# A change to a kernel

A Trainium2 kernel in raw Bass. Each change is traced through the code before it is run; then its result is given, and at the end why.

## The inputs

The reference program's inputs, by name, type and shape:

~~~text
x: float32 [12500, 128]
src: int32 [200000]
dst: int32 [200000]
edge_attr_9: float32 [200000, 9]
edge_weight: float32 [200000]
L0_gnn_Wq1: float32 [128, 128]
L0_gnn_bq1: float32 [128]
L0_gnn_Wk1: float32 [128, 128]
L0_gnn_bk1: float32 [128]
L0_gnn_Wv1: float32 [128, 128]
L0_gnn_bv1: float32 [128]
L0_gnn_We1: float32 [1, 128]
L0_gnn_Ws1: float32 [128, 128]
L0_gnn_bs1: float32 [128]
L0_gnn_Wq2: float32 [128, 128]
L0_gnn_bq2: float32 [128]
L0_gnn_Wk2: float32 [128, 128]
L0_gnn_bk2: float32 [128]
L0_gnn_Wv2: float32 [128, 128]
L0_gnn_bv2: float32 [128]
L0_gnn_We2: float32 [1, 128]
L0_gnn_Ws2: float32 [128, 128]
L0_gnn_bs2: float32 [128]
L1_gnn_w0: float32 [32, 1, 32]
L1_gnn_w1: float32 [32, 1, 32]
L1_gnn_w2: float32 [32, 1, 32]
L1_gnn_w3: float32 [32, 1, 32]
L1_gnn_w4: float32 [32, 1, 32]
~~~

## The kernel

This version passes the check below. Parts that the changes do not touch are left out, as marked.

~~~python
from contextlib import ExitStack
from math import factorial
import numpy as np
import concourse.bass as bass
from concourse import mybir
ALU = mybir.AluOpType
ACT = mybir.ActivationFunctionType
AX = mybir.AxisListType
F32 = mybir.dt.float32
BF16 = mybir.dt.bfloat16
I32 = mybir.dt.int32
P = 128
D = 128
H = 4
CH = D // H
MUL = 32
T = 24
C = 3
NCH = T // C
QW = 136
OW = 136
MW = 352
NCOEF = 13
BIG = 1e38
# ... lines 25 to 69 left out
def build(nc, x_p, src_t, dst_t, dlast, ew_t, attr_t, weights, out):
# ... lines 71 to 73 left out
    NBE, NT, G, NBLK = sizes(n_nodes, n_edges)
# ... lines 75 to 80 left out
    ew_d = scratch("slot_ew", (P, SP), F32)
    coef_d = scratch("slot_coef", (P, SP, NCOEF), F32)
    brow_d = scratch("chunk_block", (3, NBLK * P), I32)
# ... lines 84 to 87 left out
    with ExitStack() as top:
        def sem(name):
            return top.enter_context(nc.semaphore(name))
        ident = top.enter_context(nc.sbuf_tensor("ident", [P, P], F32))
        ident_b = top.enter_context(nc.sbuf_tensor("ident_b", [P, P], BF16))
        iota_b = top.enter_context(nc.sbuf_tensor("iota_b", [P, P], BF16))
        iota_i = top.enter_context(nc.sbuf_tensor("iota_i", [P, P], I32))
# ... lines 95 to 111 left out
def step_tables(nc, sem, env):
    NT, NBLK = env["NT"], env["NBLK"]
    n_nodes = env["n_nodes"]
    nb = ceil_div(n_nodes, P)
    ident, ident_b, iota_b, iota_i = env["ident"], env["ident_b"], env["iota_b"], env["iota_i"]
# ... lines 117 to 120 left out
    R = C * P
    with ExitStack() as c:
        def sb(name, shape, dt=F32):
            return c.enter_context(nc.sbuf_tensor(name, shape, dt))
# ... lines 125 to 235 left out
            def link(ins):
                n[0] += 1
                ins.then_inc(cd, 1)
                dve.wait_ge(cd, n[0])
# ... lines 240 to 299 left out
def node_phase(nc, sem, env, kind):
    NBE = env["NBE"]
# ... lines 302 to 307 left out
    with ExitStack() as c:
        def sb(nm, shape, dt=F32):
            return c.enter_context(nc.sbuf_tensor(name + nm, shape, dt))
        we_o = sb("we_o", [P, D]) if kind else None
        if kind < 2:
# ... lines 313 to 320 left out
            pT = c.enter_context(nc.psum_tensor(name + "pT", [P, 2, 512], F32))
            pq = c.enter_context(nc.psum_tensor(name + "pq", [P, 2, 512], F32))
# ... lines 323 to 342 left out
        ch = sem(name + "dve"); sq = sem(name + "sqrt"); hr = sem(name + "h"); tt = sem(name + "tr")
# ... lines 344 to 355 left out
        def done(m, q, k):
            return (2 * m + q) * KB + (k + 1)
# ... lines 358 to 368 left out
        def _(sp):
# ... lines 370 to 391 left out
        def _(pool):
# ... lines 393 to 407 left out
        def _(pe):
            if kind == 2:
                return
            def turn(m, q, k, first):
                i = (q * KB + k) % 2
                pe.wait_ge(hr, done(m, q, k))
                if not first:
                    pe.wait_ge(hs, done(m, q, k - 2))
                pe.transpose(pT[:, i, 0:D], h[:, q, k, :], ident[:, :]).then_inc(tt, 1)
# ... lines 417 to 452 left out
        def _(act):
# ... lines 454 to 474 left out
        def _(dve):
# ... lines 476 to 486 left out
            def steps(m, q, n):
# ... lines 488 to 515 left out
                def with_skip():
                    after(6)
                    if kind == 1:
                        if n == 2:
                            dve.wait_ge(tt, done(m - 1, q, KB - 1))
                        dve.tensor_tensor(h[:, q, :, :], t3[:, :, :], sin[:, q, :, :], ALU.add).then_inc(hr, KB)
                    else:
                        dve.tensor_tensor(t1[:, :, :], t3[:, :, :], sin[:, q, :, :], ALU.add).then_inc(ch, 1)
                def residual():
# ... lines 525 to 527 left out
                    dve.tensor_tensor(x1[:, q, :, :], t1[:, :, :], xin[:, q, :, :], ALU.add).then_inc(ch, 1)
                def stats():
# ... lines 530 to 534 left out
                    for k in range(KB):
                        last = dve.bn_stats(stat[:, q, k, :], rows_in[:, q, k, :])
                    last.then_inc(ch, 1)
                def aggregate():
                    after(N_ROWS + 1)
                    dve.nop(nofuse=True)
                    for k in range(KB):
                        last = dve.bn_aggr(mv[:, q, k, :], stat[:, q, k, :])
                    last.then_inc(ch, 1)
# ... lines 544 to 546 left out
                def shift():
                    after(N_ROWS + 3)
                    dve.scalar_tensor_tensor(out=nb[:, q, :], in0=mv[:, q, :, 0], scalar=-1.0, in1=rs[:, q, :],
                                             op0=ALU.mult, op1=ALU.mult).then_inc(ch, 1)
# ... lines 551 to 556 left out
            def evacuate(m, q, k, n):
# ... lines 558 to 561 left out
                dve.tensor_tensor(kvs[:, q, k, :], pk[:, i, 0:3 * D], b3[:, :], ALU.add).then_inc(kd, 1)
                dve.tensor_tensor(qtab[:, bass.ds(((2 * m + q) * KB + k) * QW, D + H)], pq[:, i, 0:D + H], bqe[:, :],
                                  ALU.add).then_inc(qd, 1)
            def batch(m, q, n, last):
                if kind == 2:
                    for _, step in steps(m, q, n):
                        step()
                    return
                ahead = [] if last else steps(*following(m, q), min(n + 1, 2))
                for k in range(KB):
                    for place, step in ahead:
                        if place == k:
                            step()
                    evacuate(m, q, k, n)
            if kind < 2:
                for _, step in steps(0, 0, 0):
                    step()
# ... lines 579 to 581 left out
def attention_sems(sem):
    names = ("oh", "ohT", "ohTc", "qmm", "prod", "qwe", "red", "al1", "alpha", "d4", "aT", "dTs", "pen", "scan1",
             "rowsT", "rw", "rowv", "cr", "fe", "fac", "cols", "cin", "scan2", "mx", "mT", "da", "p", "pp", "pw",
             "ohf", "vp", "vals", "agg", "oadd", "facps", "facn", "resc", "init")
    s = {k: sem("a_" + k) for k in names}
    for k in ("idx", "dl", "bA", "w", "bB"):
        s["ld_" + k] = [sem(f"a_ld_{k}{q}") for q in range(2)]
    s["kv"] = [[sem(f"a_kv{q}_{c}") for c in range(NCH)] for q in range(2)]
    return s
def attention_pass(nc, env, L):
    G, SP = env["G"], env["SP"]
    ident, ident_b, iota_b = env["ident"], env["ident_b"], env["iota_b"]
    qtab, otab = env["qtab"], env["otab"]
    S = env["att"]
    kv_d = env["kv_d"][L]
# ... lines 597 to 602 stand in the diff
        def psum(nm, shape, dt=F32):
            return c.enter_context(nc.psum_tensor(name + nm, shape, dt))
        kv = sb("kv", [P, 2 * T, 2 * D])
        idx = sb("idx", [P, 2 * T], I32)
        dl = sb("dl", [P, 2, T])
        wq = sb("wq", [P, 2, T])
        bA = sb("bA", [1, 2 * NCH], I32)
        bB = sb("bB", [1, 2 * NCH], I32)
        oh = sb("oh", [P, 2 * T, P], BF16)
        ohT = sb("ohT", [P, 2, C, P])
        ohf = sb("ohf", [P, 2, C, P])
        vals = sb("vals", [P, 2, C, OW])
# ... lines 615 to 619 left out
        pp = sb("pp", [P, 2, T, 2 * H])
        dTs = sb("dTs", [R4, P])
        pen = sb("pen", [R4, P + 1])
        f1 = sb("f1", [R4, P])
        b1 = sb("b1", [R4, P])
        cin = sb("cin", [R4, 2])
        mx = sb("mx", [R4, P])
        rw = sb("rw", [1, 4, H, T])
        fx = sb("fx", [1, H, T + 1])
        lx = sb("lx", [1, H, T + 1])
        dlx = sb("dlx", [1, T + 1])
        pc = sb("pc", [1, T])
        ne = sb("ne", [1, T])
        pw = sb("pw", [1, T])
        pwx = sb("pwx", [1, H, T + 1])
        qbx = sb("qbx", [1, H, T])
        bf = sb("bf", [1, H, T])
        cr = sb("cr", [1, 2, H, T])
        dm = sb("dm", [1, H])
        cf = sb("cf", [1, 1])
        fe = sb("fe", [1, H])
# ... lines 641 to 652 stand in the diff
        aT_ps = turn[0:R4, 0:P]
        dT_ps = turn[0:R4, P:2 * P]
        mT_ps = turn[:, 2 * P:2 * P + R4]
        def done(m, q, per, k):
            return (2 * m + q) * per + (L * G * per + k)
        def nth(m, n):
            return m * n + (L * (G // 2) * n + n)
# ... lines 660 to 675 stand in the diff
                sp.dma_start(dst, src).then_inc(S["ld_" + which][q], 16)
            def cols(m, q, n=T):
                return bass.ds((2 * m + q) * n, n)
            def first_loads(m, q):
                load("idx", idx[:, q * T:(q + 1) * T], env["idx_d"][:, cols(m, q)], m, q)
                load("dl", dl[:, q, :], env["dl_d"][:, cols(m, q)], m, q)
# ... lines 682 to 691 stand in the diff
                    sp.nop(nofuse=True)
# ... lines 693 to 720 stand in the diff
                for ch in range(NCH):
                    if not first:
                        pm, pq = prev(m, q, 2)
                        pool.wait_ge(S["vals"], done(pm, pq, NCH, ch + 1))
                    if ch == 0:
                        pool.wait_ge(S["ld_idx"][q], nth(m, 16))
                    pool.nop(nofuse=True)
                    for r in range(C):
# ... lines 729 to 731 left out
                            in_offset=bass.IndirectOffsetOnAxis(ap=idx[:, s:s + 1], axis=0)).then_inc(S["kv"][q][ch], 16)
            gathers(0, 0, True)
            gathers(0, 1, True)
            with pool.Fori(1, G // 2) as m:
                gathers(m, 0, False)
                gathers(m, 1, False)
        @block.tensor
        def _(pe):
# ... lines 740 to 746 stand in the diff
                    pe.wait_ge(S["ld_bA"][q], nth(m, 16))
                    pe.nop(nofuse=True)
                col = nc.values_load(bA[0:1, q * NCH + ch:q * NCH + ch + 1], engines=(mybir.EngineType.PE,), min_val=0,
                                     max_val=(env["NBE"] - 1) * QW, skip_runtime_bounds_check_because=CLAMPED)
                pe.wait_ge(S["ohTc"], done(m, q, NCH, ch + 1))
                for r in range(C):
                    last = pe.matmul(q_ps[:, ch % 2, r * QW:r * QW + D + H], ohT[:, ch % 2, r, :],
                                     qtab[:, bass.ds(col, D + H)], start=True, stop=True)
                last.then_inc(S["qmm"], 1)
            def sums(m, q, ch):
                pe.wait_ge(S["vp"], done(m, q, NCH, ch + 1))
                pe.wait_ge(S["vals"], done(m, q, NCH, ch + 1))
                for r in range(C):
# ... lines 760 to 897 stand in the diff
                    dve.wait_ge(S["red"], done(cm, cq, NCH, (ch - 1) % NCH + 1))
                dve.wait_ge(S["kv"][q][ch], nth(m, 16 * C))
                dve.wait_ge(S["qmm"], done(m, q, NCH, ch + 1))
                s = q * T + ch * C
                dve.tensor_tensor(prod[:, :, :], kv[:, s:s + C, 0:D],
                                  q_ps[:, ch % 2, 0:C * QW].rearrange("p (r w) -> p r w", w=QW)[:, :, 0:D],
                                  ALU.mult).then_inc(S["prod"], 1)
            def reduces(m, q, ch):
                dve.wait_ge(S["prod"], done(m, q, NCH, ch + 1))
                dve.tensor_reduce(alpha[:, q, :, ch * C:(ch + 1) * C].rearrange("p h r -> p r h"),
# ... lines 908 to 914 stand in the diff
                dve.tensor_tensor(vals[:, ch % 2, :, 0:D].rearrange("p r (h c) -> p r h c", h=H),
                                  kv[:, s:s + C, D:2 * D].rearrange("p r (h c) -> p r h c", h=H), pb,
                                  ALU.mult).then_inc(S["vals"], 1)
            def block_column(m, q, ch):
                return nc.values_load(bB[0:1, q * NCH + ch:q * NCH + ch + 1], engines=(mybir.EngineType.DVE,), min_val=0,
                                      max_val=(env["NBE"] - 1) * OW, skip_runtime_bounds_check_because=CLAMPED)
            def add_sums(m, q, ch, col):
                dve.wait_ge(S["agg"], done(m, q, NCH, ch + 1))
                if ch:
                    dve.wait_ge(S["oadd"], done(m, q, NCH, ch))
                else:
                    dve.wait_ge(S["resc"], done(m, q, 2, 2))
                ob = otab[:, bass.ds(col, OW)]
                dve.tensor_tensor(ob, agg[:, ch % 2, 0:OW], ob, ALU.add).then_inc(S["oadd"], 1)
            def scores(m, q):
                dve.wait_ge(S["ld_w"][q], nth(m, 16))
                dve.wait_ge(S["qwe"], done(m, q, NCH, NCH))
                wb = wq[:, q, :].unsqueeze(1).to_broadcast((P, H, T))
                dve.tensor_tensor(tmp[:, :, :], qw[:, q, :, :], wb, ALU.mult).then_inc(S["al1"], 1)
                dve.wait_ge(S["al1"], done(m, q, 1, 1))
# ... lines 935 to 982 stand in the diff
                dve.tensor_scalar(fac[0:1, :], fe[0:1, :], -1.0, None, ALU.add).then_inc(S["fac"], 1)
            def below_max(m, q):
                dve.wait_ge(S["mT"], done(m, q, 1, 1))
# ... lines 986 to 1042 stand in the diff
            dve.memset(dlx[0:1, :], -BIG)
            dve.memset(pwx[0:1, :, :], -BIG)
            dve.memset(qbx[0:1, :, :], -BIG)
# ... lines 1046 to 1059 stand in the diff
    G, NBE = env["G"], env["NBE"]
    iota_b = env["iota_b"]
    mtab = env["mtab"]
    with ExitStack() as c:
        def sb(nm, shape, dt=F32):
            return c.enter_context(nc.sbuf_tensor("m_" + nm, shape, dt))
        hv = sb("hv", [P, 2 * T, D])
        idx = sb("idx", [P, 2 * T], I32)
        dl = sb("dl", [P, 2, T])
        co = sb("co", [P, 2, T, NCOEF])
        bB = sb("bB", [1, 2 * NCH], I32)
        oh = sb("oh", [P, 2, C, P])
        vals = sb("vals", [P, 2, C, MW])
# ... lines 1073 to 1075 left out
        prod12 = c.enter_context(nc.psum_tensor("m_prod12", [P, 2, 512], F32))
        co_ps = c.enter_context(nc.psum_tensor("m_co_ps", [P, 2, 512], F32))
        agg = c.enter_context(nc.psum_tensor("m_agg", [P, 2, 512], F32))
# ... lines 1079 to 1082 left out
        earlier = 2 * (G // 2) * 16 * C
        cs = sem("m_coef"); sq = sem("m_apart"); a0 = sem("m_a0"); a1 = sem("m_a1"); pr = sem("m_prod")
        p01 = sem("m_first_two"); rd = sem("m_vec"); ag = sem("m_agg_s"); ad = sem("m_add"); z = sem("m_zero")
        def done(m, q, per, k):
            return (2 * m + q) * per + k
        def prev(m, q, by=1):
            return (m, q - by) if q - by >= 0 else (m - 1, q - by + 2)
        block = c.enter_context(nc.Block())
        def whole(eng, group):
            group(0, 0, 0)
            group(0, 1, 1)
            with eng.Fori(1, G // 2) as m:
                group(m, 0, 2)
                group(m, 1, 2)
        def back(m, q, ch):
            return (m, q, ch - 1) if ch >= 2 else (*prev(m, q), NCH + ch - 1)
        @block.sync
        def _(sp):
            def group(m, q, n):
                cols = bass.ds((2 * m + q) * T, T)
                if n == 2:
                    pm, pq = prev(m, q, 2)
                    sp.wait_ge(a1, done(pm, pq, NCH, NCH))
                    sp.nop(nofuse=True)
                sp.dma_start(idx[:, q * T:(q + 1) * T], env["idx_d"][:, cols]).then_inc(li[q], 16)
                if n == 2:
                    sp.wait_ge(ad, done(pm, pq, NCH, NCH))
                    sp.nop(nofuse=True)
                    sp.wait_ge(a0, done(pm, pq, NCH, NCH))
                    sp.nop(nofuse=True)
                    sp.wait_ge(cs, done(pm, pq, 1, 1))
                    sp.nop(nofuse=True)
                sp.dma_start(dl[:, q, :], env["dl_d"][:, cols]).then_inc(ld[q], 16)
                sp.dma_start(co[:, q, :, :], env["coef_d"][:, cols, :]).then_inc(ld[q], 16)
                sp.dma_start(bB[:, q * NCH:(q + 1) * NCH], env["brow_d"][2:3, bass.ds((2 * m + q) * NCH, NCH)]).then_inc(ld[q], 16)
            whole(sp, group)
        @block.gpsimd
        def _(pool):
            def group(m, q, n):
                for ch in range(NCH):
                    if n == 2:
                        pm, pq = prev(m, q, 2)
                        pool.wait_ge(rd, done(pm, pq, NCH, ch + 1))
                        pool.wait_ge(a0, done(pm, pq, NCH, ch + 1))
# ... lines 1127 to 1136 left out
        def _(act):
            act.wait_ge(z, 1)
            def group(m, q, n):
                act.wait_ge(ld[q], m * 48 + 48)
                if n == 2:
                    pm, pq = prev(m, q, 2)
# ... lines 1143 to 1145 left out
                for ch in range(NCH):
                    if n or ch >= 2:
                        act.wait_ge(ag, done(*back(m, q, ch)[:2], NCH, back(m, q, ch)[2]))
                    for r in range(C):
                        s = ch * C + r
                        last = act.activation(apart[:, ch % 2, r, :], iota_b[:, :], ACT.Square, scale=-1.0, bias=dl[:, q, s:s + 1])
# ... lines 1152 to 1160 left out
        def _(pe):
            pe.wait_ge(z, 1)
            def group(m, q, n):
                for ch in range(NCH):
# ... lines 1165 to 1169 left out
                    for r in range(C):
                        last = pe.matmul(agg[:, ch % 2, 0:MW], oh[:, ch % 2, r, :], vals[:, ch % 2, r, :],
# ... lines 1172 to 1175 left out
        def _(dve):
# ... lines 1177 to 1179 left out
            def block_column(m, q, ch):
                return nc.values_load(bB[0:1, q * NCH + ch:q * NCH + ch + 1], engines=(mybir.EngineType.DVE,), min_val=0,
                                      max_val=(NBE - 1) * MW, skip_runtime_bounds_check_because=CLAMPED)
            def add_sums(m, q, ch, col):
                dve.wait_ge(ag, done(m, q, NCH, ch + 1))
                if not (isinstance(m, int) and m == 0 and q == 0 and ch == 0):
                    dve.wait_ge(ad, done(m, q, NCH, ch))
                mb = mtab[:, bass.ds(col, MW)]
                dve.tensor_tensor(mb, agg[:, ch % 2, 0:MW], mb, ALU.add).then_inc(ad, 1)
            def group(m, q, n):
                dve.wait_ge(ld[q], m * 48 + 48)
                dve.wait_ge(cs, done(m, q, 1, 1))
                for ch in range(NCH):
# ... lines 1193 to 1211 left out
                    before = (bm, bq, bc - 1) if n or ch >= 2 else None
                    if before:
                        col = block_column(*before)
                    out = vals[:, ch % 2, :, D + 96:MW]
                    flat = lambda i: prod12[:, i, 0:C * D].rearrange("p (r w) -> p r w", r=C)
# ... lines 1217 to 1223 left out
            for ch in (NCH - 2, NCH - 1):
                col = block_column(G // 2 - 1, 1, ch)
                add_sums(G // 2 - 1, 1, ch, col)
def final_phase(nc, sem, env):
    NBE = env["NBE"]
# ... lines 1229 to 1239 left out
    with ExitStack() as c:
        def sb(nm, shape, dt=F32):
            return c.enter_context(nc.sbuf_tensor("f_" + nm, shape, dt))
# ... lines 1243 to 1248 left out
        pT = c.enter_context(nc.psum_tensor("f_pT", [P, 2, 512], F32))
        po = c.enter_context(nc.psum_tensor("f_po", [P, 2, 512], F32))
# ... lines 1251 to 1254 left out
        def done(m, q, k):
            return (2 * m + q) * KB + (k + 1)
# ... lines 1257 to 1272 left out
        def _(sp):
# ... lines 1274 to 1282 left out
        def _(pool):
# ... lines 1284 to 1291 left out
        def _(pe):
            def turn(m, q, k, first):
                i = (q * KB + k) % 2
                pe.wait_ge(rn, done(m, q, k))
                if not first:
                    pe.wait_ge(mc, done(m, q, k - 2))
                for j, w in enumerate(KS):
                    last = pe.transpose(pT[0:w, i, j * P:(j + 1) * P], rows_now[:, i, j * P:j * P + w], ident[:, :])
                last.then_inc(tt, 1)
            def batch(m, q, n):
                for k in range(KB):
                    i = (q * KB + k) % 2
                    nxt = after(m, q, k, 1)
# ... lines 1305 to 1309 left out
                    for j, w in enumerate(KS):
                        last = pe.matmul(po[:, i, 0:D], mT[0:w, i, j, :], wbig[0:w, j, :], start=(j == 0), stop=(j == 2))
# ... lines 1312 to 1316 left out
        def _(act):
# ... lines 1318 to 1327 left out
        def _(dve):
# ... lines 1329 to 1353 left out
def kernel(**inputs):
# ... lines 1355 to 1360 left out
    NBE, NT, _, _ = sizes(n_nodes, n_edges)
# ... lines 1362 to 1394 left out
~~~

## The check

Each version is built for the chip and then run in the instruction-level simulator with its race detector on. The run must end, and the outputs must be finite and agree with the reference within bounds. A version can fail by a data race, a semaphore race, a deadlock, NaN or inf, wrong values, a read of memory that it has not written, or a refusal by the build. The simulator fills memory that was never written with NaN and refuses most reads of bytes that still belong to an earlier tile. The race detector takes semaphore waits and drains, with what follows from them, as order. Queue order serves between TensorE's matmuls and transposes, except in the row-tile case below; on another engine it does not order a compute instruction's write after an earlier compute instruction's read, whatever the distance. It also counts as data races, when nothing orders them, two engines on one PSUM bank and 32-partition quadrant, reads included; two matmuls from different row tiles of one tiling mode into one bank and quadrant; and two Pool instructions in which different Q7 cores both read or both write the same 16 partitions, the cores being counted from each operand's start partition. A wait on an engine's compute instruction covers its earlier compute instructions. Most reads of SBUF or PSUM bytes last written under another tensor's name are refused, padding included.

## Change 1, to the kernel above

~~~diff
--- before.py
+++ after.py
@@ -597,6 +597,7 @@
     name = f"e{L}_"
     R4 = H * T
     NR = 9
+    LAG = 5
     with ExitStack() as c:
         def sb(nm, shape, dt=F32):
             return c.enter_context(nc.sbuf_tensor(name + nm, shape, dt))
@@ -641,12 +642,13 @@
         fac = sb("fac", [1, H])
         facn = sb("facn", [P, H])
         one = sb("one", [1, 1])
-        ohT_ps = psum("ohT_ps", [P, 2, 1024], BF16)
+        ohT_ps = psum("ohT_ps", [P, 1024], BF16)
         q_ps = psum("q_ps", [P, 2, 512])
         agg = psum("agg", [P, 2, 512])
         turn = psum("turn", [P, 512])
+        p_ps = psum("p_ps", [P, 512])
         small = psum("small", [P, 512])
-        p2 = small[:, 0:R4].rearrange("p (h t) -> p h t", h=H)
+        p2 = p_ps[:, 0:R4].rearrange("p (h t) -> p h t", h=H)
         fac_ps = small[:, R4:R4 + H]
         col_ps = small[0:R4, R4 + H:R4 + H + 2]
         row_ps = small[0:1, R4 + H + 2:R4 + H + 2 + 4 * R4]
@@ -660,16 +662,30 @@
         def prev(m, q, by=1):
             return (m, q - by) if q - by >= 0 else (m - 1, q - by + 2)
         block = c.enter_context(nc.Block())
-        def drive(a_part, b_part, order):
-            order(0, 0, True, False, 0)
-            order(0, 1, True, True, 1)
-        def schedule(eng, iteration):
-            iteration(0, 0, True, False, 0)
-            iteration(0, 1, True, True, 1)
-            with eng.Fori(1, G // 2) as m:
-                iteration(m, 0, True, True, 2)
-                iteration(m, 1, True, True, 2)
-            iteration(G // 2, 0, False, True, 2)
+        def turns(eng, turn):
+            turn(0, 0, 0)
+            turn(0, 1, 1)
+            with eng.Fori(1, G // 2 - 1) as m:
+                turn(m, 0, 2)
+                turn(m, 1, 2)
+            turn(G // 2 - 1, 0, G - 2)
+            turn(G // 2 - 1, 1, G - 1)
+            turn(G // 2, 0, G)
+            turn(G // 2, 1, G + 1)
+        def ahead(m, q, ch, by, g):
+            if ch + by < NCH:
+                return (m, q, ch + by)
+            return None if g == G - 1 else (m, 1, ch + by - NCH) if q == 0 else (m + 1, 0, ch + by - NCH)
+        def summed(m, q, ch, g):
+            if ch >= LAG:
+                return (*prev(m, q), ch - LAG) if 1 <= g <= G else None
+            return (*prev(m, q, 2), ch - LAG + NCH) if g >= 2 else None
+        def before(m, q, u):
+            if u:
+                return (m, q, u - 1)
+            return None if isinstance(m, int) and m == 0 and q == 0 else (*prev(m, q), NCH - 1)
+        def early(m, q, ch):
+            return isinstance(m, int) and m == 0 and q == 0 and ch < 2
         @block.sync
         def _(sp):
             def load(which, dst, src, m, q):
@@ -682,10 +698,10 @@
                 load("bA", bA[:, q * NCH:(q + 1) * NCH], env["brow_d"][0:1, cols(m, q, NCH)], m, q)
             first_loads(0, 0)
             first_loads(0, 1)
-            def iteration(m, q, a, b, n):
-                if not a:
+            def turn(m, q, g):
+                if g >= G:
                     return
-                if n >= 1:
+                if 1 <= g < G - 1:
                     pm, pq = prev(m, q)
                     nm, nq = (m, 1) if q == 0 else (m + 1, 0)
                     sp.wait_ge(S["prod"], done(pm, pq, NCH, NCH))
@@ -693,28 +709,16 @@
                     sp.wait_ge(S["d4"], done(pm, pq, 1, 1))
                     sp.nop(nofuse=True)
                     first_loads(nm, nq)
-                if n == 2:
-                    pm, pq = prev(m, q, 2)
+                pm, pq = prev(m, q, 2)
+                if g >= 2:
                     sp.wait_ge(S["pw"], done(pm, pq, 1, 1))
                     sp.nop(nofuse=True)
+                load("w", wq[:, q, :], env["ew_d"][:, cols(m, q)], m, q)
+                if g >= 2:
                     sp.wait_ge(S["oadd"], done(pm, pq, NCH, NCH))
                     sp.nop(nofuse=True)
-                load("w", wq[:, q, :], env["ew_d"][:, cols(m, q)], m, q)
                 load("bB", bB[:, q * NCH:(q + 1) * NCH], env["brow_d"][1:2, cols(m, q, NCH)], m, q)
-            iteration(0, 0, True, False, 0)
-            iteration(0, 1, True, True, 1)
-            with sp.Fori(1, G // 2 - 1) as m:
-                iteration(m, 0, True, True, 2)
-                iteration(m, 1, True, True, 2)
-            m = G // 2 - 1
-            iteration(m, 0, True, True, 2)
-            pm, pq = prev(m, 1, 2)
-            sp.wait_ge(S["pw"], done(pm, pq, 1, 1))
-            sp.nop(nofuse=True)
-            sp.wait_ge(S["oadd"], done(pm, pq, NCH, NCH))
-            sp.nop(nofuse=True)
-            load("w", wq[:, 1, :], env["ew_d"][:, cols(m, 1)], m, 1)
-            load("bB", bB[:, NCH:2 * NCH], env["brow_d"][1:2, cols(m, 1, NCH)], m, 1)
+            turns(sp, turn)
         @block.gpsimd
         def _(pool):
             def gathers(m, q, first):
@@ -740,7 +744,7 @@
             def turn_onehot(m, q, ch):
                 pe.wait_ge(S["oh"], done(m, q, NCH, ch + 1))
                 for r in range(C):
-                    last = pe.transpose(ohT_ps[:, ch % 2, r * P:(r + 1) * P], oh[:, q * T + ch * C + r, :], ident_b[:, :])
+                    last = pe.transpose(ohT_ps[:, r * P:(r + 1) * P], oh[:, q * T + ch * C + r, :], ident_b[:, :])
                 last.then_inc(S["ohT"], 1)
             def q_rows(m, q, ch):
                 if ch == 0:
@@ -760,138 +764,117 @@
                     last = pe.matmul(agg[:, ch % 2, 0:OW], ohf[:, ch % 2, r, :], vals[:, ch % 2, r, :],
                                      start=(r == 0), stop=(r == C - 1))
                 last.then_inc(S["agg"], 1)
-            def iteration(m, q, a, b, n):
+            def turn(m, q, g):
                 hm, hq = prev(m, q)
-                if n == 0:
-                    turn_onehot(m, q, 0)
+                chain = 1 <= g <= G
                 for ch in range(NCH):
-                    if a and ch + 1 < NCH:
-                        turn_onehot(m, q, ch + 1)
-                    elif a:
-                        nm, nq = (m, 1) if q == 0 else (m + 1, 0)
-                        last_group = isinstance(m, int) and 2 * m + q == G - 1
-                        if not last_group:
-                            turn_onehot(nm, nq, 0)
-                    if a:
-                        q_rows(m, q, ch)
-                    if b and ch == 0:
+                    if g < G and ahead(m, q, ch, 1, g):
+                        q_rows(*ahead(m, q, ch, 1, g))
+                    if chain and ch == 0:
                         pe.wait_ge(S["alpha"], done(hm, hq, 1, 1))
                         pe.wait_ge(S["d4"], done(hm, hq, 1, 1))
                         pe.transpose(aT_ps, alpha[:, hq, :, :].rearrange("p h t -> p (h t)"), ident[:, :])
                         pe.transpose(dT_ps, d4[:, :, :].rearrange("p h t -> p (h t)"), ident[:, :]).then_inc(S["aT"], 1)
-                    if b and ch == 1:
+                    if chain and ch == 1:
                         pe.wait_ge(S["scan1"], done(hm, hq, 2, 2))
                         for j, col in enumerate((f1[:, P - 1:P], b1[:, 0:1], dTs[:, 0:1], dTs[:, P - 1:P])):
                             last = pe.transpose(row_ps[0:1, j * R4:(j + 1) * R4], col, ident[0:R4, 0:R4])
                         last.then_inc(S["rowsT"], 1)
-                    if b and ch == 2:
+                    if chain and ch == 3:
                         pe.wait_ge(S["cr"], done(hm, hq, 2, 2))
                         for j in range(2):
                             last = pe.matmul(col_ps[:, j:j + 1], cr[0:1, j, :, :].rearrange("p h t -> p (h t)"), one[0:1, 0:1],
                                              start=True, stop=True)
                         last.then_inc(S["cols"], 1)
-                    if b and ch == 3:
+                    if chain and ch == 4:
                         pe.wait_ge(S["mx"], done(hm, hq, 1, 1))
                         pe.transpose(mT_ps, mx[:, :], ident[0:R4, 0:R4]).then_inc(S["mT"], 1)
-                    if b and ch >= 4:
-                        u = 2 * (ch - 4)
-                        if u == 0:
-                            pe.wait_ge(S["ohf"], done(hm, hq, NCH, 1))
-                            pe.wait_ge(S["fac"], done(hm, hq, 1, 1))
-                            pe.matmul(fac_ps, ohf[0:1, 0, 0, :], fac[0:1, :], start=True, stop=True).then_inc(S["facps"], 1)
-                        sums(hm, hq, u)
-                        sums(hm, hq, u + 1)
-            iteration(0, 0, True, False, 0)
-            iteration(0, 1, True, True, 1)
-            with pe.Fori(1, G // 2 - 1) as m:
-                iteration(m, 0, True, True, 2)
-                iteration(m, 1, True, True, 2)
-            iteration(G // 2 - 1, 0, True, True, 2)
-            iteration(G // 2 - 1, 1, True, True, 2)
-            iteration(G // 2, 0, False, True, 2)
+                    if chain and ch == 5:
+                        pe.wait_ge(S["ohf"], done(hm, hq, NCH, 1))
+                        pe.wait_ge(S["fac"], done(hm, hq, 1, 1))
+                        pe.matmul(fac_ps, ohf[0:1, 0, 0, :], fac[0:1, :], start=True, stop=True).then_inc(S["facps"], 1)
+                    if g < G and ahead(m, q, ch, 2, g):
+                        turn_onehot(*ahead(m, q, ch, 2, g))
+                    if summed(m, q, ch, g):
+                        sums(*summed(m, q, ch, g))
+            turn_onehot(0, 0, 0)
+            pe.wait_ge(S["ohTc"], done(0, 0, NCH, 1))
+            turn_onehot(0, 0, 1)
+            q_rows(0, 0, 0)
+            turns(pe, turn)
         @block.scalar
         def _(act):
             def copy_ohT(m, q, ch):
-                cm, cq = (m, q) if ch >= 2 else prev(m, q)
                 act.wait_ge(S["ohT"], done(m, q, NCH, ch + 1))
-                if not (isinstance(m, int) and m == 0 and q == 0 and ch < 2):
+                if not early(m, q, ch):
+                    cm, cq = (m, q) if ch >= 2 else prev(m, q)
                     act.wait_ge(S["qmm"], done(cm, cq, NCH, (ch - 2) % NCH + 1))
-                act.activation(ohT[:, ch % 2, :, :].rearrange("p r n -> p (r n)"), ohT_ps[:, ch % 2, 0:C * P],
+                act.activation(ohT[:, ch % 2, :, :].rearrange("p r n -> p (r n)"), ohT_ps[:, 0:C * P],
                                ACT.Copy).then_inc(S["ohTc"], 1)
-            def iteration(m, q, a, b, n):
+            def onehots_32(m, q, u):
+                if not early(m, q, u):
+                    cm, cq = (m, q) if u >= 2 else prev(m, q)
+                    act.wait_ge(S["agg"], done(cm, cq, NCH, (u - 2) % NCH + 1))
+                act.activation(ohf[:, u % 2, :, :], oh[:, q * T + u * C:q * T + (u + 1) * C, :],
+                               ACT.Copy).then_inc(S["ohf"], 1)
+            def weights_in(m, q, u):
+                if u == 0:
+                    act.wait_ge(S["pw"], done(m, q, 1, 1))
+                act.activation(vals[:, u % 2, :, D:OW], pp[:, q, u * C:(u + 1) * C, :], ACT.Copy).then_inc(S["vp"], 1)
+            def turn(m, q, g):
                 hm, hq = prev(m, q)
-                if n == 0:
-                    copy_ohT(m, q, 0)
+                chain = 1 <= g <= G
                 for ch in range(NCH):
-                    if a and ch + 1 < NCH:
-                        copy_ohT(m, q, ch + 1)
-                    elif a:
-                        nm, nq = (m, 1) if q == 0 else (m + 1, 0)
-                        if not (isinstance(m, int) and 2 * m + q == G - 1):
-                            copy_ohT(nm, nq, 0)
-                    if b and ch >= 4:
-                        for u in (2 * (ch - 4), 2 * (ch - 4) + 1):
-                            cm, cq = (hm, hq) if u >= 2 else prev(hm, hq)
-                            first = (n == 1) and u < 2
-                            if not first:
-                                act.wait_ge(S["agg"], done(cm, cq, NCH, (u - 2) % NCH + 1))
-                            act.activation(ohf[:, u % 2, :, :], oh[:, hq * T + u * C:hq * T + (u + 1) * C, :],
-                                           ACT.Copy).then_inc(S["ohf"], 1)
-                            if u == 0:
-                                act.wait_ge(S["pw"], done(hm, hq, 1, 1))
-                            act.activation(vals[:, u % 2, :, D:OW], pp[:, hq, u * C:(u + 1) * C, :],
-                                           ACT.Copy).then_inc(S["vp"], 1)
-                    if a:
-                        if ch == 0 and n == 2:
+                    if g < G:
+                        if ch == 0 and g >= 2:
                             pm, pq = prev(m, q, 2)
                             act.wait_ge(S["alpha"], done(pm, pq, 1, 1))
                         act.wait_ge(S["prod"], done(m, q, NCH, ch + 1))
                         act.activation(qw[:, q, :, ch * C:(ch + 1) * C].rearrange("p h r -> p r h"),
                                        q_ps[:, ch % 2, 0:C * QW].rearrange("p (r w) -> p r w", w=QW)[:, :, D:D + H],
                                        ACT.Copy).then_inc(S["qwe"], 1)
-                    if b and ch == 0:
+                    if chain and ch == 0:
                         act.wait_ge(S["aT"], done(hm, hq, 1, 1))
                         act.activation(dTs[:, :], dT_ps, ACT.Copy, scale=KEY).then_inc(S["dTs"], 1)
-                    if b and ch == 1:
+                    if chain and ch == 1:
                         act.wait_ge(S["rowsT"], done(hm, hq, 1, 1))
                         act.activation(rw[0:1, :, :, :].rearrange("p k h t -> p (k h t)"), row_ps[0:1, 0:4 * R4],
                                        ACT.Copy).then_inc(S["rw"], 1)
-                    if b and ch == 2:
+                    if chain and ch == 3:
                         act.wait_ge(S["cols"], done(hm, hq, 1, 1))
                         act.activation(cin[:, :], col_ps, ACT.Copy).then_inc(S["cin"], 1)
                         act.wait_ge(S["rowv"], done(hm, hq, NR, 8))
                         act.activation(fe[0:1, :], dm[0:1, :], ACT.Exp, scale=SCALE).then_inc(S["fe"], 1)
-                    if b and ch == 3:
+                    if chain and ch == LAG:
+                        weights_in(hm, hq, 0)
+                    nxt = summed(m, q, ch + 1, g) if ch + 1 < NCH else \
+                        summed(*((m, 1) if q == 0 else (m + 1, 0)), 0, g + 1)
+                    if nxt:
+                        onehots_32(*nxt)
+                        if nxt[2]:
+                            weights_in(*nxt)
+                    if g < G and ahead(m, q, ch, 2, g):
+                        copy_ohT(*ahead(m, q, ch, 2, g))
+                    if chain and ch == 4:
                         act.wait_ge(S["da"], done(hm, hq, 1, 1))
                         act.activation(p2, tmp[:, :, :], ACT.Exp, scale=SCALE).then_inc(S["p"], 1)
                         act.activation(pp[:, hq, :, 0:H].rearrange("p t h -> p h t"), tmp[:, :, :], ACT.Exp,
                                        scale=SCALE).then_inc(S["pp"], 1)
-            iteration(0, 0, True, False, 0)
-            iteration(0, 1, True, True, 1)
-            with act.Fori(1, G // 2 - 1) as m:
-                iteration(m, 0, True, True, 2)
-                iteration(m, 1, True, True, 2)
-            iteration(G // 2 - 1, 0, True, True, 2)
-            iteration(G // 2 - 1, 1, True, True, 2)
-            iteration(G // 2, 0, False, True, 2)
+            copy_ohT(0, 0, 0)
+            copy_ohT(0, 0, 1)
+            turns(act, turn)
         @block.vector
         def _(dve):
-            def onehots(m, q, ch, n):
+            def onehots(m, q, ch):
                 if ch == 0:
                     dve.wait_ge(S["ld_dl"][q], nth(m, 16))
-                if n == 2:
+                if not (isinstance(m, int) and m == 0):
                     pm, pq = prev(m, q, 2)
                     dve.wait_ge(S["ohf"], done(pm, pq, NCH, ch + 1))
                 for r in range(C):
                     s = ch * C + r
                     last = dve.tensor_scalar(oh[:, q * T + s, :], iota_b[:, :], dl[:, q, s:s + 1], None, ALU.is_equal)
                 last.then_inc(S["oh"], 1)
-            def onehots_ahead(m, q, ch, n):
-                if ch + 2 < NCH:
-                    onehots(m, q, ch + 2, n)
-                elif not (isinstance(m, int) and 2 * m + q == G - 1):
-                    nm, nq = (m, 1) if q == 0 else (m + 1, 0)
-                    onehots(nm, nq, ch + 2 - NCH, 2 if n >= 1 else n)
             def products(m, q, ch):
                 if not (isinstance(m, int) and m == 0 and q == 0 and ch == 0):
                     cm, cq = (m, q) if ch else prev(m, q)
@@ -908,7 +891,9 @@
                                   prod[:, :, :].rearrange("p r (h c) -> p r h c", h=H), AX.X, ALU.add).then_inc(S["red"], 1)
             def weighted(m, q, ch):
                 cm, cq = (m, q) if ch >= 2 else prev(m, q)
-                if not (isinstance(m, int) and m == 0 and q == 0 and ch < 2):
+                if ch == 0:
+                    dve.wait_ge(S["p"], done(m, q, 1, 1))
+                if not early(m, q, ch):
                     dve.wait_ge(S["agg"], done(cm, cq, NCH, (ch - 2) % NCH + 1))
                 s = q * T + ch * C
                 pb = p2[:, :, ch * C:(ch + 1) * C].rearrange("p h r -> p r h").unsqueeze(3).to_broadcast((P, C, H, CH))
@@ -935,48 +920,57 @@
                 dve.wait_ge(S["red"], done(m, q, NCH, NCH))
                 dve.tensor_tensor(alpha[:, q, :, :], alpha[:, q, :, :], tmp[:, :, :], ALU.add).then_inc(S["alpha"], 1)
                 dve.tensor_copy(d4[:, :, :], dl[:, q, :].unsqueeze(1).to_broadcast((P, H, T))).then_inc(S["d4"], 1)
-            def row_scans(m, q):
+            def row_keys(m, q):
                 dve.wait_ge(S["dTs"], done(m, q, 1, 1))
                 dve.tensor_tensor(pen[:, 1:P], dTs[:, 0:P - 1], dTs[:, 1:P], ALU.subtract).then_inc(S["pen"], 1)
+            def row_scans(m, q):
                 dve.wait_ge(S["pen"], done(m, q, 1, 1))
                 dve.tensor_tensor_scan(f1[:, :], pen[:, 0:P], aT_ps, -BIG, ALU.add, ALU.max).then_inc(S["scan1"], 1)
                 dve.tensor_tensor_scan(b1[:, ::-1], pen[:, P:0:-1], aT_ps[:, ::-1], -BIG, ALU.add,
                                        ALU.max).then_inc(S["scan1"], 1)
-            def carries(m, q):
-                k = [0]
-                def link(ins):
-                    k[0] += 1
-                    ins.then_inc(S["rowv"], 1)
-                    dve.wait_ge(S["rowv"], done(m, q, NR, k[0]))
-                dve.wait_ge(S["rw"], done(m, q, 1, 1))
-                d_first, d_last = rw[0:1, 2, 0, :], rw[0:1, 3, 0, :]
-                dve.tensor_copy(fx[0:1, :, 1:T + 1], rw[0:1, 0, :, :])
-                link(dve.tensor_copy(dlx[0:1, 1:T + 1], d_last))
-                dve.tensor_tensor(pw[0:1, :], d_first, d_last, ALU.subtract)
-                link(dve.tensor_tensor(ne[0:1, :], dlx[0:1, 0:T], d_first, ALU.not_equal))
-                dve.tensor_scalar(cf[0:1, :], ne[0:1, 0:1], -1.0, 1.0, ALU.mult, ALU.add)
-                link(dve.tensor_scalar(pc[0:1, :], ne[0:1, :], -BIG, None, ALU.mult))
+            def carries(m, q, step):
                 def wide(ap, n):
                     return ap.unsqueeze(1).to_broadcast((1, H, n))
-                dve.tensor_tensor(qbx[0:1, :, 0:T - 1], wide(pw[0:1, 0:T - 1], T - 1), wide(pc[0:1, 1:T], T - 1), ALU.add)
-                link(dve.tensor_tensor(pwx[0:1, :, 1:T + 1], wide(pw[0:1, :], T), wide(pc[0:1, :], T), ALU.add))
                 flat = lambda ap: ap.rearrange("p h t -> p (h t)")
-                link(dve.tensor_tensor_scan(flat(bf[0:1, :, :])[:, ::-1], flat(qbx[0:1, :, :])[:, ::-1],
-                                            rw[0:1, 1, :, :].rearrange("p h t -> p (h t)")[:, ::-1], -BIG, ALU.add, ALU.max))
-                link(dve.tensor_tensor_scan(flat(lx[0:1, :, :]), flat(pwx[0:1, :, :]), flat(fx[0:1, :, :]), 0.0,
-                                            ALU.add, ALU.max))
-                dve.tensor_tensor(cr[0:1, 1, :, 0:T - 1], bf[0:1, :, 1:T], wide(pc[0:1, 1:T], T - 1), ALU.add).then_inc(S["cr"], 1)
-                dve.tensor_tensor(cr[0:1, 0, :, :], lx[0:1, :, 0:T], wide(pc[0:1, :], T), ALU.add).then_inc(S["cr"], 1)
-                link(dve.tensor_tensor(dm[0:1, :], fx[0:1, :, 0], bf[0:1, :, 0], ALU.subtract))
-                link(dve.tensor_scalar(dm[0:1, :], dm[0:1, :], 0.0, cf[0:1, 0:1], ALU.min, ALU.mult))
-                dve.tensor_copy(fx[0:1, :, 0], lx[0:1, :, T])
-                link(dve.tensor_copy(dlx[0:1, 0:1], dlx[0:1, T:T + 1]))
-                assert k[0] == NR
-            def maxima(m, q):
+                d_first, d_last = rw[0:1, 2, 0, :], rw[0:1, 3, 0, :]
+                if step == 1:
+                    dve.wait_ge(S["rw"], done(m, q, 1, 1))
+                else:
+                    dve.wait_ge(S["rowv"], done(m, q, NR, step - 1))
+                if step == 1:
+                    dve.tensor_copy(fx[0:1, :, 1:T + 1], rw[0:1, 0, :, :])
+                    last = dve.tensor_copy(dlx[0:1, 1:T + 1], d_last)
+                elif step == 2:
+                    dve.tensor_tensor(pw[0:1, :], d_first, d_last, ALU.subtract)
+                    last = dve.tensor_tensor(ne[0:1, :], dlx[0:1, 0:T], d_first, ALU.not_equal)
+                elif step == 3:
+                    dve.tensor_scalar(cf[0:1, :], ne[0:1, 0:1], -1.0, 1.0, ALU.mult, ALU.add)
+                    last = dve.tensor_scalar(pc[0:1, :], ne[0:1, :], -BIG, None, ALU.mult)
+                elif step == 4:
+                    dve.tensor_tensor(qbx[0:1, :, 0:T - 1], wide(pw[0:1, 0:T - 1], T - 1), wide(pc[0:1, 1:T], T - 1), ALU.add)
+                    last = dve.tensor_tensor(pwx[0:1, :, 1:T + 1], wide(pw[0:1, :], T), wide(pc[0:1, :], T), ALU.add)
+                elif step == 5:
+                    last = dve.tensor_tensor_scan(flat(bf[0:1, :, :])[:, ::-1], flat(qbx[0:1, :, :])[:, ::-1],
+                                                  rw[0:1, 1, :, :].rearrange("p h t -> p (h t)")[:, ::-1], -BIG, ALU.add, ALU.max)
+                elif step == 6:
+                    last = dve.tensor_tensor_scan(flat(lx[0:1, :, :]), flat(pwx[0:1, :, :]), flat(fx[0:1, :, :]), 0.0,
+                                                  ALU.add, ALU.max)
+                elif step == 7:
+                    dve.tensor_tensor(cr[0:1, 1, :, 0:T - 1], bf[0:1, :, 1:T], wide(pc[0:1, 1:T], T - 1), ALU.add).then_inc(S["cr"], 1)
+                    dve.tensor_tensor(cr[0:1, 0, :, :], lx[0:1, :, 0:T], wide(pc[0:1, :], T), ALU.add).then_inc(S["cr"], 1)
+                    last = dve.tensor_tensor(dm[0:1, :], fx[0:1, :, 0], bf[0:1, :, 0], ALU.subtract)
+                elif step == 8:
+                    last = dve.tensor_scalar(dm[0:1, :], dm[0:1, :], 0.0, cf[0:1, 0:1], ALU.min, ALU.mult)
+                else:
+                    dve.tensor_copy(fx[0:1, :, 0], lx[0:1, :, T])
+                    last = dve.tensor_copy(dlx[0:1, 0:1], dlx[0:1, T:T + 1])
+                last.then_inc(S["rowv"], 1)
+            def full_scans(m, q):
                 dve.wait_ge(S["cin"], done(m, q, 1, 1))
                 dve.tensor_tensor_scan(f1[:, :], pen[:, 0:P], aT_ps, cin[:, 0:1], ALU.add, ALU.max).then_inc(S["scan2"], 1)
                 dve.tensor_tensor_scan(b1[:, ::-1], pen[:, P:0:-1], aT_ps[:, ::-1], cin[:, 1:2], ALU.add,
                                        ALU.max).then_inc(S["scan2"], 1)
+            def maxima(m, q):
                 dve.wait_ge(S["scan2"], done(m, q, 2, 2))
                 dve.tensor_tensor(mx[:, :], f1[:, :], b1[:, :], ALU.max).then_inc(S["mx"], 1)
                 dve.wait_ge(S["fe"], done(m, q, 1, 1))
@@ -986,57 +980,59 @@
                 dve.tensor_tensor(tmp[:, :, :].rearrange("p h t -> p (h t)"), alpha[:, q, :, :].rearrange("p h t -> p (h t)"),
                                   mT_ps, ALU.subtract).then_inc(S["da"], 1)
             def times_weight(m, q):
+                dve.wait_ge(S["ld_bB"][q], nth(m, 16))
                 dve.wait_ge(S["pp"], done(m, q, 1, 1))
                 wb = wq[:, q, :].unsqueeze(2).to_broadcast((P, T, H))
                 dve.tensor_tensor(pp[:, q, :, H:2 * H], pp[:, q, :, 0:H], wb, ALU.mult).then_inc(S["pw"], 1)
-            def rescale(m, q):
-                col = block_column(m, q, 0)
+            def factor(m, q):
                 dve.wait_ge(S["facps"], done(m, q, 1, 1))
                 dve.tensor_scalar(facn[:, :], fac_ps, 1.0, None, ALU.add).then_inc(S["facn"], 1)
+            def rescale(m, q, col):
                 dve.wait_ge(S["facn"], done(m, q, 1, 1))
+                if before(m, q, 0):
+                    pm, pq, _ = before(m, q, 0)
+                    dve.wait_ge(S["oadd"], done(pm, pq, NCH, NCH))
                 ov = otab[:, bass.ds(col, D)].rearrange("p (h c) -> p h c", h=H)
                 op = otab[:, bass.ds(col + D, 2 * H)].rearrange("p (k h) -> p k h", h=H)
                 dve.tensor_tensor(ov, ov, facn[:, :].unsqueeze(2).to_broadcast((P, H, CH)), ALU.mult).then_inc(S["resc"], 1)
                 dve.tensor_tensor(op, op, facn[:, :].unsqueeze(1).to_broadcast((P, 2, H)), ALU.mult).then_inc(S["resc"], 1)
-            def iteration(m, q, a, b, n):
+            places = {(0, 4): (row_keys,), (0, 5): (row_scans,), (1, 4): (1,), (1, 5): (2,), (2, 1): (3,), (2, 2): (4,),
+                      (2, 3): (5, 6), (2, 4): (7,), (2, 5): (8,), (3, 1): (9,), (3, 4): (full_scans,), (3, 5): (maxima,),
+                      (4, 4): (below_max,), (5, 1): (times_weight,), (5, 4): (factor,)}
+            def turn(m, q, g):
                 hm, hq = prev(m, q)
-                if n == 0:
-                    onehots(m, q, 0, 0)
-                    onehots(m, q, 1, 0)
+                def chain(ch, place):
+                    if 1 <= g <= G:
+                        for piece in places.get((ch, place), ()):
+                            if isinstance(piece, int):
+                                carries(hm, hq, piece)
+                            else:
+                                piece(hm, hq)
                 for ch in range(NCH):
-                    u = 2 * (ch - 4)
-                    if b and u >= 0:
-                        if u == 0:
-                            rescale(hm, hq)
-                            dve.wait_ge(S["p"], done(hm, hq, 1, 1))
-                        weighted(hm, hq, u)
-                    before = prev(hm, hq) + (NCH - 1,) if ch == 0 and n == 2 else (hm, hq, u - 1) if b and u > 0 else None
-                    if before:
-                        col = block_column(*before)
-                    if a:
+                    now = summed(m, q, ch, g)
+                    was = before(*now) if now else None
+                    if g < G:
                         products(m, q, ch)
-                        onehots_ahead(m, q, ch, n)
-                    if before:
-                        add_sums(*before, col)
-                    if b and ch == 3:
-                        below_max(hm, hq)
-                    if b and u >= 0:
-                        weighted(hm, hq, u + 1)
-                        col = block_column(hm, hq, u)
-                    if a:
+                    chain(ch, 1)
+                    if was:
+                        col = block_column(*was)
+                    if now and now[2] == 0:
+                        col0 = block_column(*now)
+                    if g < G and ahead(m, q, ch, 2, g):
+                        onehots(*ahead(m, q, ch, 2, g))
+                    chain(ch, 2)
+                    if now:
+                        weighted(*now)
+                    chain(ch, 3)
+                    if g < G:
                         reduces(m, q, ch)
-                    if b and u >= 0:
-                        add_sums(hm, hq, u, col)
-                    if b and ch == 0:
-                        row_scans(hm, hq)
-                    if b and ch == 1:
-                        carries(hm, hq)
-                    if b and ch == 2:
-                        maxima(hm, hq)
-                    if b and ch == 3:
-                        dve.wait_ge(S["ld_bB"][hq], nth(hm, 16))
-                        times_weight(hm, hq)
-                if a:
+                    chain(ch, 4)
+                    if was:
+                        add_sums(*was, col)
+                    chain(ch, 5)
+                    if now and now[2] == 0:
+                        rescale(hm, hq, col0)
+                if g < G:
                     scores(m, q)
             dve.memset(pen[:, :], 0.0)
             dve.memset(fx[0:1, :, :], 0.0)
@@ -1046,14 +1042,9 @@
             dve.memset(cr[0:1, :, :, :], -BIG)
             dve.memset(one[0:1, :], 1.0).then_inc(S["init"], 1)
             dve.wait_ge(S["init"], L + 1)
-            iteration(0, 0, True, False, 0)
-            iteration(0, 1, True, True, 1)
-            with dve.Fori(1, G // 2 - 1) as m:
-                iteration(m, 0, True, True, 2)
-                iteration(m, 1, True, True, 2)
-            iteration(G // 2 - 1, 0, True, True, 2)
-            iteration(G // 2 - 1, 1, True, True, 2)
-            iteration(G // 2, 0, False, True, 2)
+            onehots(0, 0, 0)
+            onehots(0, 0, 1)
+            turns(dve, turn)
             col = block_column(G // 2 - 1, 1, NCH - 1)
             add_sums(G // 2 - 1, 1, NCH - 1, col)
 def message_pass(nc, sem, env):
~~~

### Trace

1. Hunks in order.
 - `LAG = 5` is added.
 - PSUM: `ohT_ps` shrinks to one bank, `p_ps` is new, and `p2` moves from `small` to `p_ps`.
 - `drive`/`schedule` give way to `turns`, `ahead`, `summed`, `before`, `early`. There is one more turn, (G//2, 1, G+1).
 - Sync: load guards go by g, and the `w` load moves ahead of the `oadd` wait.
 - PE: `q_rows` runs one chunk ahead, one-hot transposes two ahead, `sums` lags five chunks.
 - ACT: `onehots_32` and `weights_in` are split out, with `onehots_32` one chunk ahead.
 - DVE: the carry steps are spread by `places`; `weighted` waits on `p`; `rescale` waits on `oadd`; the tail is `turns` plus one `add_sums`.

2. PSUM space. `ohT_ps` 1024 bf16 is 2 KiB, one bank. With `q_ps` 2, `agg` 2, `turn` 1, `p_ps` 1, `small` 1 the total is 8 banks of 8. It fits.

3. Can PE overwrite the single `ohT_ps` bank while ACT reads it? In a turn, `q_rows(ch+1)` waits `ohTc` for ch+1, and only then does `turn_onehot(ch+2)` run. The prologue has `pe.wait_ge(S["ohTc"], done(0, 0, NCH, 1))` between chunks 0 and 1. Each write follows the copy of the chunk before it.

4. `q_ps`: `q_rows(ch+1)` reuses the bank of ch-1. ACT issues `copy_ohT(ch+1)` in chunk ch-1, after its `qwe` copy of ch-1, which itself waited `prod`. The `ohTc` wait therefore covers both readers. At ch = 7, next chunk 0 reuses bank 0, last used by chunk 6; `copy_ohT` of next chunk 0 is in ACT's chunk 6. Ordered.

5. `p2`: ACT rewrites it in chunk 4 after `S["da"]`. DVE runs `weighted` of the old group, u = 4-5+8 = 7, earlier in chunk 4, and `below_max` is at (4, 4). A wait on an engine's compute instruction covers its earlier compute instructions, so the old reads are finished.

6. `turn` and `small` banks. `aT` and `dT` follow `alpha` and `d4`; DVE scans follow `dTs`; `mT` follows `mx`. In `small`, rows, then `rw`, then `cr`, then `cols`, then `cin`, `fe`, `fac`, `facps`, `factor` form one chain. The next rows wait `scan1`, issued by DVE after `factor`. No two engines overlap there.

7. Carries: step 9 no longer has its own wait, and step 1 of the next group rewrites `dlx`. `maxima` waits `scan2`, which DVE increments after step 9, so step 9 is covered before the next group.

8. Sync. Turn g waits `prod` and `d4` of g-1 and loads idx, dl, bA of g+1. `w` follows `pw` of g-2. `bB` follows `oadd` of g-2 chunk 7, which DVE reaches in turn g, chunk 5, just after u = 0 of group g-1. `bB` of g is first read after `times_weight` in turn g+1, which waits `ld_bB`. No cycle appears. For g >= G the function returns.

9. `oh` reuse: DVE in turn g, chunk 6 writes chunk 0 of g+1 and waits `ohf` of g-1, 0, which ACT issues in turn g, chunk 4. Chunk 7 needs `ohf` of g-1, 1, from ACT's chunk 5. That ACT copy needs `agg` of g-2 chunk 7, which PE does in chunk 4. It resolves.

10. `agg` and `vals`: `sums(u)` waits `vals(u)`, and DVE issued `add_sums(u-2)` before `weighted(u)`. For `vals` columns D:OW, ACT's `onehots_32(u)` has already waited `agg` of u-2. `rescale` waits the previous group's last `oadd`, and u = 0 then waits `resc`. Closed.

11. Does `summed` cover each group once? For DVE and PE, turn 1 gives group 0, u = 0..2 at chunks 5..7. A middle turn g gives group g-2, u = 3..7, then group g-1, u = 0..2. Turn G gives G-2 then G-1. Turn G+1, chunks 0..4, gives group G-1, u = 3..7, and chunks 5..7 give None because g <= G fails. Last u = 7 is added after `turns`. These two engines are correct.

12. ACT asks one chunk further: `summed(*((m, 1) if q == 0 else (m + 1, 0)), 0, g + 1)` at ch = 7.
 - Turn 0: `summed(0, 1, 0, 1)` has g = 1, so None.
 - Turn 1: `summed(1, 0, 0, 2)` gives (0, 0, 3). Right.
 - Loop, q = 1: `summed(m+1, 0, 0, 3)` gives (m, 0, 3). Right.
 - Turn G: `summed(G//2, 1, 0, G+1)` gives (G//2-1, 1, 3). Right.
 - Turn G+1, with m = G//2 and q = 1: the call is `summed(G//2+1, 0, 0, G+2)`. Here ch = 0 is below LAG, so the second return applies: `if g >= 2 else None`. It has no upper bound. `prev(G//2+1, 0, 2)` is (G//2, 0), so the result is (G//2, 0, 3), group G, which does not exist.

13. Is that result stopped by a guard? `if nxt:` is the only test, and the tuple is true. `onehots_32(G//2, 0, 3)` runs; `early` is false since m is not 0. With u = 3 it executes `act.wait_ge(S["agg"], done(G//2, 0, NCH, 2))`, that is 8G + 8LG + 2.

14. What does `agg` reach? `sums` alone increments it, once per chunk: 8G per layer, so 8G(L+1) at the end of layer L. The wait is for 8G(L+1) + 2. PE has no further `sums` in this pass (step 11), and a later layer's increments come after this block. In layer 0 ACT stands at 8G + 2 with the semaphore at 8G. Nothing can supply the two missing increments.

15. Could another fault come sooner? Names `p_ps`, `places`, `row_keys`, `factor` are defined before use, and the local functions called `turn` do not disturb `aT_ps`, formed earlier from the tile. In the printed lines no unordered access turned up in steps 3 to 10. The stranded wait needs no particular schedule.

16. Forecast: the data order of the new pipeline holds, but ACT's look-ahead on the final drain turn asks for chunk 3 of a group past the end and waits on `agg` for ever. A hang at the end of the first attention pass is expected.

Verdict before the run: it deadlocks (chance of passing: 4 in 100).

### Result

The version deadlocked.

~~~text
DeadlockException: Deadlock detected!
simulate(): machine quiescent with 7 timeline(s) still parked — deadlock:
  Core 0: SP waits for PL, PL waits for SP.
  The program has branches, so an instruction said to be still to come may never run.
  Core 0: SP is stuck at I-5795 (EventSemaphore, just before kernel.py:374): barrier_Pool_Activation_PE_DVE_SP_release (Sem97) is 0 and must be >= 1. PL I-5798 (EventSemaphore, just before kernel.py:397) would add 4, but comes 1 instruction after I-5797, where PL is stuck; 5 more instructions would add to it.
  Core 0: PL is stuck at I-5797 (EventSemaphore): barrier_Pool_Activation_PE_DVE_SP_gather (Sem96) is 3 and must be >= 4. SP I-6909 (Drain, just before kernel.py:692) would add 1, but comes 31 instructions after I-5795, where SP is stuck; 20 more instructions would add to it.
  Core 0: ACT is stuck at I-4162 (Activation, kernel.py:818): a_agg (Sem149) is 624 and must be >= 626. PE I-7698 (Matmult, kernel.py:764) would add 1, but comes 373 instructions after I-5791, where PE is stuck; 47 more instructions would add to it.
  Core 0: PE is stuck at I-5791 (EventSemaphore, just before kernel.py:416): barrier_Pool_Activation_PE_DVE_SP_release (Sem97) is 0 and must be >= 1. PL I-5798 (EventSemaphore, just before kernel.py:397) would add 4, but comes 1 instruction after I-5797, where PL is stuck; 5 more instructions would add to it.
  ... the rest is left out
~~~

## Trying a fix

Steps 12 to 14 found this fault. ACT's `a_agg` (Sem149) at 624 is their 8G, so G is 78, and 626 is their 8G + 2 with L = 0. A repair must bound `summed`'s second return at G + 1, its last real turn; `summed` serves all three engines.

~~~diff
--- before.py
+++ after.py
@@ -680,5 +680,5 @@
             if ch >= LAG:
                 return (*prev(m, q), ch - LAG) if 1 <= g <= G else None
-            return (*prev(m, q, 2), ch - LAG + NCH) if g >= 2 else None
+            return (*prev(m, q, 2), ch - LAG + NCH) if 2 <= g <= G + 1 else None
         def before(m, q, u):
             if u:
~~~

The only call with g = G + 2 is ACT's last look-ahead, which now returns None, so ACT reaches the end of the block. Turn G still asks with G + 1 and keeps u = 3 of the last group; loop turns pass 2 or 3, far below 79. No semaphore count or space changes. The remaining risk is a fault in a later layer or a race hidden behind the hang; steps 3 to 10 hold for every layer. Chance of passing: 87 in 100.

The patched version passed the check.

The pass confirms that `summed` past turn G + 1 was the only fault that stopped the check, and that no race or second hang lay behind it in any layer; the patched version was not run on a chip. The patch cures the fault and gives up no overlap or part of the change. "A repair must bound `summed`'s second return" is too strong: a guard on ACT's own query at `ch` = 7 would also do.

## Why change 1 failed

The rule is that a wait above the number of reachable increments never ends; it follows from the code and the message. Before the change, ACT copied one-hots only for the iteration's own `hm, hq`, with `u` at most 7, so each copy had its `sums`. A chip would hang as well: the Trainium skill's page on debugging Trainium hangs lists an unsatisfiable semaphore wait as a usual cause.

The trace in hindsight. The trace's forecast was right. Steps 12 to 14 decided it and hold: the query past the end returns a tuple, no guard stops it, and PE supplies no further increments in that pass. Step 15 found no unordered access in the printed lines, which fits the pass of the patched version, since that version shares every other line of the change; that pass speaks for the simulator only. The deciding steps did not rest on left-out lines.

To carry over. When a software pipeline gains a look-ahead query, evaluate its bounds helper at the furthest turn that the query can name, here the last drain turn plus one, and compare the resulting wait target with the total increments that the producer makes.
